# A change to a kernel

A Trainium2 kernel in raw Bass. Each change is traced through the code before it is run; then its result is given, and at the end why.

## The inputs

From the reference program:

~~~python
kernel_name = 'mk_perceiver_d1_seqx_r2_5db698'
~~~

The reference program's inputs, by name, type and shape:

~~~text
x: float32 [8, 128, 512]
ctx_1024: float32 [8, 2048, 512]
mask_BxS2_bk1: bool [8, 2048]
L0_xattn_Wq: float32 [512, 1024]
L0_xattn_Wkv: float32 [512, 2048]
L0_xattn_Wo: float32 [1024, 512]
L0_xattn_bo: float32 [512]
L0_attn_w_cq: float32 [512, 96]
L0_attn_g_qnorm: float32 [96]
L0_attn_w_dq_nope: float32 [96, 512]
L0_attn_w_dq_rope: float32 [96, 1024]
L0_attn_w_ckv: float32 [512, 32]
L0_attn_g_kvnorm: float32 [32]
L0_attn_w_dk_nope: float32 [32, 512]
L0_attn_w_dv: float32 [32, 512]
L0_attn_w_krope: float32 [512, 64]
L0_attn_w_imp: float32 [512, 1]
L0_attn_w_selk: float32 [512, 1536]
L0_attn_w_selv: float32 [512, 512]
L0_attn_w_wink: float32 [512, 1536]
L0_attn_w_winv: float32 [512, 512]
L0_attn_w_gate: float32 [512, 3]
L0_attn_w_proj: float32 [512, 512]
L0_ffn_Wq: float32 [512, 512]
L0_ffn_Wk_c: float32 [512, 128]
L0_ffn_Wv_c: float32 [512, 128]
L0_ffn_Wk: float32 [128, 512]
L0_ffn_Wv: float32 [128, 512]
L0_ffn_Wo: float32 [512, 512]
L0_ffn_W_shared_in: float32 [512, 2048]
L0_ffn_W_shared_out: float32 [1024, 512]
L0_ffn_W1_shared: float32 [512, 2048]
L0_ffn_W2_experts: float32 [8, 1024, 512]
L0_ffn_Wg_gate: float32 [512, 2]
L0_ffn_We_gate: float32 [512, 8]
L0_ffn_group_bias: float32 [2]
L0_ffn_expert_bias: float32 [8]
L0_ffn_norm1_w: float32 [512]
L0_ffn_norm2_w: float32 [512]
~~~

## The kernel

This version passes the check below. Parts that the changes do not touch are left out, as marked.

~~~python
from contextlib import ExitStack
import numpy as np
import concourse.bass as bass
from concourse import mybir
F32 = mybir.dt.float32
F32R = mybir.dt.float32r
I32 = mybir.dt.int32
U8 = mybir.dt.uint8
ALU = mybir.AluOpType
ACT = mybir.ActivationFunctionType
AX = mybir.AxisListType
P = 128
B = 8
D = 512
# ... lines 15 to 21 left out
BLK = 512
# ... lines 23 to 57 left out
def layernorm_(v, c, out, x, stats, col):
# ... lines 59 to 61 left out
    return v.tensor_scalar(out, x, col[:, 0:1], col[:, 3:4], ALU.subtract, ALU.mult)
# ... lines 63 to 66 left out
def stage_queries(nc, x, wq, wkv, ctx_t, ident, q_hi_d, q_lo_d, WKV, C, RAW):
    (W_hi, W_lo), (C_hi, C_lo) = WKV, C
    with ExitStack() as ctx:
        sb = lambda n, s, d=F32: ctx.enter_context(nc.sbuf_tensor("qa_" + n, s, d))
        sem = lambda n: ctx.enter_context(nc.semaphore("qa_" + n))
        QR = 3
        I = sb("ident", [P, P])
# ... lines 74 to 95 left out
        PIECES += [(W_hi[:, k], W_lo[:, k]) for k in range(KC)]
        PIECES += [tuple(flat(c[:, n]) for c in (C_hi, C_lo)) for n in range(2)]
        raw = lambda n: flat(RAW[:, n % 2])
        @block.sync
        def _(sp):
            def load(n):
                if n >= 2:
                    sp.wait_ge(lo_split, n - 1)
                if n < 2:
                    dst = RAW[:, n].rearrange("p k f -> p (k f)").rearrange("p (k f) -> p k f", k=2)
# ... lines 106 to 108 left out
                else:
                    sp.dma_start(RAW[:, n % 2], ctx_t[n - 2 - KC]).then_inc(raw_in[n % 2], 16)
# ... lines 111 to 135 left out
        def _(g):
            for n, (hi, lo) in enumerate(PIECES):
                g.wait_ge(hi_split, n + 1)
                g.tensor_tensor(lo, raw(n), hi.bitcast(F32), ALU.subtract).then_inc(lo_split, 1)
        @block.vector
        def _(v):
            c = Chain(v, vchain, 0, 0)
            for hb in range(2):
# ... lines 144 to 150 left out
                for b in bs:
                    v.tensor_scalar(X[:, b], X[:, b], mom[:, b, 0:1], rs[:, 1, b:b + 1], ALU.subtract, ALU.mult).then_inc(normed, 1)
                for b in bs:
                    v.wait_ge(xt_hi, b + 1)
                    t_ = slice(b * P, (b + 1) * P)
                    v.tensor_tensor(XT_lo[:, :, t_], ps_t[:, b % 2].rearrange("p (k f) -> p k f", k=KC), XT_hi[:, :, t_].bitcast(F32),
                                    ALU.subtract).then_inc(xt_lo, 1)
            for n in range(NQ):
                v.wait_ge(hi_done, n + 1)
                v.tensor_tensor(QL_[:, n % QR, :], ps_q[:, n % 2, :], QH[:, n % QR, :].bitcast(F32), ALU.subtract).then_inc(lo_done, 1)
        @block.scalar
        def _(a):
            def split(n):
                a.wait_ge(raw_in[n % 2], 16 * (n // 2 + 1))
                a.copy(PIECES[n][0], raw(n)).then_inc(hi_split, 1)
            def turned_hi(b):
                a.wait_ge(turned, b + 1)
                a.copy(XT_hi[:, :, b * P:(b + 1) * P], ps_t[:, b % 2].rearrange("p (k f) -> p k f", k=KC)).then_inc(xt_hi, 1)
            split(0)
            split(1)
            for b in range(B):
                turned_hi(b)
            split(2)
            split(3)
            for n in range(NQ):
# ... lines 176 to 178 left out
                a.copy(QH[:, n % QR, :], ps_q[:, n % 2, :]).then_inc(hi_done, 1)
                if n in (0, 2, 4, 6):
                    split(4 + n // 2)
        @block.tensor
        def _(t_):
# ... lines 184 to 193 left out
            for n, (c, t) in enumerate(GROUPS):
# ... lines 195 to 203 left out
def stage_cross(nc, ctx_t, mask, q_hi_d, q_lo_d, o_t, WKV, C, RAW):
    (W_hi, W_lo), (C_hi, C_lo) = WKV, C
    with ExitStack() as ctx:
        sb = lambda n, s, d=F32: ctx.enter_context(nc.sbuf_tensor(n, s, d))
        sem = lambda n: ctx.enter_context(nc.semaphore(n))
# ... lines 209 to 258 left out
        def has_kv(s, last):
            return not (last and s >= SL - BS + KT)
        def has_split(s, last):
            return s % BS >= KT and not (last and s // BS + 2 >= SLB)
# ... lines 263 to 275 left out
        def _(sp):
            sp.dma_start(mask_u8[:], mask).then_inc(mask_in, 16)
            def load(i, m):
                at = i * (M // BLK) + (m // SLB) * (M // BLK) + m % (M // BLK)
                sp.dma_start(RAW[:, m % 2], ctx_t[bass.ds(at, 1)].rearrange("o p k f -> (o p) k f")).then_inc(raw_in[m % 2], 16)
# ... lines 281 to 295 left out
            def body(i, first, last):
                for s in range(SL):
                    S = i * SL + s
                    if s % BS == 0:
                        m = s // BS + 3
                        if not (last and m >= SLB) and not (first and m < 4):
# ... lines 302 to 306 left out
                    if s == SL // 2 and not last:
# ... lines 308 to 317 left out
        def _(g):
# ... lines 319 to 325 left out
            def group_steps(i, s, first):
                for n in after(s % SL, 3):
                    if n >= 0 or not first:
                        g.wait_ge(es_hi, 4 * i + n + 1)
                        g.tensor_tensor(ES_lo[:], ES[:, n % 2], ES_hi[:].bitcast(F32), ALU.subtract).then_inc(es_lo, 1)
# ... lines 331 to 346 left out
            def body(i, first, last):
                for s in range(SL):
                    S = i * SL + s
                    sums(i, s, first)
                    if has_split(s, last):
                        n, k = s // BS, s % BS - KT
                        g.wait_ge(chi_done, KC * (i * SLB + n) + k + 1)
                        g.tensor_tensor(C_lo[:, n % 2, k, :], RAW[:, n % 2, k, :], C_hi[:, n % 2, k, :].bitcast(F32),
                                        ALU.subtract).then_inc(clo_done, 1)
# ... lines 356 to 367 left out
        def _(a):
            def evac_hi(u, par, kind, n):
                a.wait_ge(proj_done, u + 1)
                a.copy(kv_slice(True, kind, n), ps_view(par, kind)).then_inc(kv_hi, 1)
            for u, (kind, n) in enumerate(AHEAD):
                evac_hi(u, u, kind, n)
            def group_steps(i, s, first):
                s %= SL
                for n in after(s, 2):
                    if n >= 0 or not first:
# ... lines 378 to 381 left out
                        a.copy(ES_hi[:], ES[:, n % 2]).then_inc(es_hi, 1)
                for n in after(s, 3):
                    if n >= 0 or not first:
# ... lines 385 to 389 left out
                        for hh in range(2):
                            a.copy(T1[hh * DH:(hh + 1) * DH], o4[0:DH, :, hh, 1, :]).then_inc(o_copied, 1)
                            a.copy(T2[hh * DH:(hh + 1) * DH], o4[DH:P, :, hh, 0, :]).then_inc(o_copied, 1)
            def body(i, first, last):
                for s in range(SL):
                    S = i * SL + s
                    if s and has_kv(s - 1, last) or s == 0 and not first:
# ... lines 397 to 406 left out
                    if has_split(s, last):
# ... lines 408 to 411 left out
                        a.copy(C_hi[:, n % 2, k, :], RAW[:, n % 2, k, :]).then_inc(chi_done, 1)
# ... lines 413 to 417 left out
        def _(v):
# ... lines 419 to 423 left out
            def evac_lo(kv, u, kind, n):
                v.wait_ge(kv_hi, kv + 1)
                v.tensor_tensor(kv_slice(False, kind, n), ps_view(u, kind), kv_slice(True, kind, n).bitcast(F32),
                                ALU.subtract).then_inc(p_free, 1)
            for u, (kind, n) in enumerate(AHEAD):
# ... lines 429 to 451 left out
            def body(i, first, last):
                for s in range(SL):
# ... lines 454 to 459 left out
                    if s and has_kv(s - 1, last) or s == 0 and not first:
# ... lines 461 to 469 left out
            def exp_lo(i, s):
                v.wait_ge(expd, i * SL + s + 1)
                v.tensor_tensor(E2[:, s % 2, :, 1, :], E[:, s % 2].rearrange("p (j q) -> p j q", j=GRP),
                                E2[:, s % 2, :, 0, :].bitcast(F32), ALU.subtract).then_inc(e_lo, 1)
# ... lines 474 to 479 left out
        def _(t):
            def project(kind, n, hf, cb, par):
                m = 0
                for k in range(KC):
                    for w, c in ((W_lo, C_hi), (W_hi, C_lo), (W_hi, C_hi)):
# ... lines 485 to 513 left out
            for u, (kind, n) in enumerate(AHEAD):
# ... lines 515 to 519 left out
            def body(i, first, last):
                for s in range(SL):
                    S = i * SL + s
                    hf, blk, GL, kt = place(s)
                    if s < 2 or has_kv(s - 2, last):
# ... lines 525 to 529 left out
                    for pr in range(2):
                        c = 2 * GL + pr
                        for n, (k_, q_) in enumerate(((K_lo, Q_hi), (K_hi, Q_lo), (K_hi, Q_hi))):
# ... lines 533 to 537 left out
                    if has_kv(s, last):
# ... lines 539 to 553 left out
GK, GV = G4 * QK, G4 * VH
NW = 2 * GK + 2 * GV
def round_weights(wts, RAW, g):
    at, out = 0, []
    for w, n in zip(wts, (GK, GK, GV, GV)):
        out.append((RAW[:, :, at:at + n], w.rearrange("(k p) n -> p k n", p=P)[:, :, bass.ds(g * n, n)]))
        at += n
    return out
def stage_front(nc, x, o_t, x1_d, wts, tables, keep, ROWS, prefetch):
# ... lines 563 to 565 left out
    with ExitStack() as ctx:
        sb = lambda n, s, d=F32: ctx.enter_context(nc.sbuf_tensor("t_" + n, s, d))
        I = sb("ident", [P, P])
# ... lines 569 to 590 left out
        bank = lambda n, w=512, rows=P: ps[0:rows, n * 512:n * 512 + w]
# ... lines 592 to 596 left out
        names = '''const_in wo_split_hi wo_split_lo vchain setup x_biased ot_hi ot_lo
            xo_done x1_done x_normed x_turned xt_hi xt_lo s3_done s3_copied nq_done nq_turned ck_turned nqt_copied
            gate_done gate_shifted gate_expd kr_done'''.split()
# ... lines 600 to 647 left out
        def _(g):
            g.memset(MEAN[:], 1.0 / P).then_inc(setup, 1)
            for b in range(B):
                par = b % 2
                g.wait_ge(ot_hi, b + 1)
                g.tensor_tensor(OT_lo[:, par], flat(OT[:, par]), OT_hi[:, par].bitcast(F32), ALU.subtract).then_inc(ot_lo, 1)
# ... lines 654 to 658 left out
        def _(a):
            def split(b):
                a.wait_ge(loaded[b % 2], 16 * (b // 2 + 1))
                if b >= 2:
                    a.wait_ge(xo_done, b - 1)
                a.copy(OT_hi[:, b % 2], flat(OT[:, b % 2])).then_inc(ot_hi, 1)
            split(0)
            for j in range(4):
                a.wait_ge(wo_in[j], 16)
                a.copy(flat(WO_hi[:, 2 * j:2 * j + 2]), flat(WO_raw[:, 2 * j:2 * j + 2])).then_inc(wo_split_hi, 1)
            split(1)
            for k in STEPS:
                if k + 2 < B:
                    split(k + 2)
                if 0 <= k - 1 < B:
                    b = k - 1
                    a.wait_ge(x_turned, b + 1)
                    a.copy(XT_hi[:, :, b * P:(b + 1) * P], bank(2 + b % 2).rearrange("p (k f) -> p k f", k=KC)).then_inc(xt_hi, 1)
# ... lines 677 to 679 left out
        def _(v):
            c = Chain(v, vchain, 0, 0)
            link = c.link
            for j in range(4):
                v.wait_ge(wo_split_hi, j + 1)
                v.tensor_tensor(flat(WO_lo[:, 2 * j:2 * j + 2]), flat(WO_raw[:, 2 * j:2 * j + 2]),
                                flat(WO_hi[:, 2 * j:2 * j + 2]).bitcast(F32), ALU.subtract).then_inc(wo_split_lo, 1)
            for k in STEPS:
# ... lines 688 to 699 left out
                if 0 <= k - 1 < B:
# ... lines 701 to 703 left out
                    v.tensor_tensor(XT_lo[:, :, s_], bank(2 + b % 2).rearrange("p (k f) -> p k f", k=KC), XT_hi[:, :, s_].bitcast(F32),
                                    ALU.subtract).then_inc(xt_lo, 1)
# ... lines 706 to 712 left out
            for r, s_ in enumerate((slice(0, QL), slice(QL, QL + KVL))):
# ... lines 714 to 717 left out
            for r, s_ in enumerate((slice(0, QL), slice(QL, QL + KVL))):
# ... lines 719 to 723 left out
            v.tensor_tensor(gs[:, 0], bank(6, 3 * B).rearrange("p (b g) -> p b g", b=B), ms[:, 0, 0:B].unsqueeze(2).broadcast_to([P, B, 3]),
                            ALU.subtract).then_inc(gate_shifted, 1)
# ... lines 726 to 742 left out
        def _(t):
            for k in STEPS:
# ... lines 745 to 754 left out
                            mm = t.matmul(bank(b % 2), o[:, b % 2, kk * P:(kk + 1) * P], w[:, kk, :], start=n == 0, stop=n == 23)
                            n += 1
                    mm.then_inc(xo_done, 1)
                if 0 <= k - 1 < B:
                    b = k - 1
                    if b == 0:
                        t.wait_ge(ident_in, 16)
                    t.wait_ge(x_normed, b + 1)
                    if b >= 2:
                        t.wait_ge(xt_lo, b - 1)
                    for kk in range(KC):
                        mm = t.transpose(bank(2 + b % 2)[:, kk * P:(kk + 1) * P], XN[:, b % 2, kk * P:(kk + 1) * P], I[:])
                    mm.then_inc(x_turned, 1)
                if 0 <= k - 2 < B:
                    b = k - 2
                    if b == 0:
                        t.wait_ge(const_in, 16 * NC)
                        t.wait_ge(setup, 1)
                    t.wait_ge(xt_lo, b + 1)
                    if b >= 2:
                        t.wait_ge(s3_copied, b - 1)
                    for kk in range(KC):
                        for n, xt in enumerate((XT_lo, XT_hi)):
                            mm = t.matmul(bank(4 + b % 2, NS), xt[:, kk, b * P:(b + 1) * P].bitcast(F32), WS[:, kk, :],
                                          start=kk == 0 and n == 0, stop=kk == KC - 1 and n == 1)
                    mm.then_inc(s3_done, 1)
            t.wait_ge(s3_copied, B)
            t.matmul(bank(6, 3 * B), MEAN[:], S3[:, :, NS - 3:NS], start=True, stop=True).then_inc(gate_done, 1)
            for n, (o, s_, w) in enumerate(((0, slice(0, QL), QL), (2, slice(QL, QL + KVL), KVL))):
                t.wait_ge(nq_done, n + 1)
                for b in range(B):
                    mm = t.transpose(ps[0:w, o * 512 + b * P:o * 512 + (b + 1) * P], NQ[:, b, s_], I[:])
                mm.then_inc((nq_turned, ck_turned)[n], 1)
def stage_attend(nc, wts, tables, keep, O2, RAW):
    w_dqn, w_dqr, w_dkn, w_dv, w_selk, w_selv, w_wink, w_winv = wts
    ident, rope, causal = tables
    XT_hi, XT_lo, NQT, CKT, KRT, GATE = keep
    with ExitStack() as ctx:
        sb = lambda n, s, d=F32: ctx.enter_context(nc.sbuf_tensor("a_" + n, s, d))
        PARTS = ((0, GK), (GK, 2 * GK), (2 * GK, NW))
        I = sb("ident", [P, P])
        ROPE_T = sb("rope", [P, 2, ROPE])
        CAUSAL = sb("causal", [P, 3, P])
        W_hi = sb("w_hi", [P, KC, NW], F32R)
        W_lo = sb("w_lo", [P, KC, NW], F32R)
        DQK = sb("dqk", [P, GK])
        DQ, DK = DQK[0:QL, :], DQK[QL:QL + KVL, 0:2 * GV]
        K1_, KS_, KW_, Q_ = range(4)
        T4 = sb("t4", [P, B, 4, G4, QK])
        V3 = sb("v3", [P, B, 3, G4, VH])
        QT = sb("qt", [QK, 2, G4, P])
        K3T = sb("k3t", [QK, 2, G4, 3, P])
        S = sb("s", [P, 3, 12, P])
        PT = sb("pt", [P, 12, P])
        R = flat(PT[:]).rearrange("p (a n d) -> p a n d", a=2, n=12)
        mx = sb("mx", [P, 2, 12])
        rec = sb("rec", [P, 2, 12])
        ps = ctx.enter_context(nc.psum_tensor("a_ps", [P, 8 * 512], F32))
        bank = lambda n, w=512, rows=P: ps[0:rows, n * 512:n * 512 + w]
        sem = lambda n: ctx.enter_context(nc.semaphore("a_" + n))
        const_in, w_in, dq_in, w_hi_done, w_lo_done, kr_set = (sem(n) for n in
            ("const_in", "w_in", "dq_in", "w_hi_done", "w_lo_done", "kr_set"))
        vchain = sem("vchain")
        ks_done, kw_done, vv_done, q_done = sem("ks_done"), sem("kw_done"), sem("vv_done"), sem("q_done")
        ks_copied, kw_copied, vv_copied, q_copied, roped = sem("ks_copied"), sem("kw_copied"), sem("vv_copied"), sem("q_copied"), sem("roped")
        ring_done, ring_copied = sem("ring_done"), sem("ring_copied")
        s_done, s_read, s_maxed, s_shifted, s_expd, rec_done, s_scaled, pv_done, o_read = (sem(n) for n in
# ... lines 822 to 827 stand in the diff
        index = {u: n for n, u in enumerate(RING)}
        def copied(eng, g, u):
            eng.wait_ge(ring_copied, len(RING) * g + index[u] + 1)
        def ring_copy(a, g, u):
            kind, b, n = u
            src = bank(4 + index[u] % 3)
            a.wait_ge(ring_done, len(RING) * g + index[u] + 1)
            if kind == "p":
                if b > 0:
                    a.wait_ge(pv_done, B * g + b)
                a.copy(flat(PT[:, 4 * n:4 * n + 4]), src).then_inc(ring_copied, 1)
            else:
                dst = QT[:, b % 2] if n == Q_ else K3T[:, b % 2, :, n, :]
                a.copy(dst, src[0:QK].rearrange("p (h f) -> p h f", h=G4)).then_inc(ring_copied, 1)
        def rounds(eng, body):
            body(0, True, False)
            with eng.Fori(1, NR - 1) as g:
                body(g, False, False)
            body(NR - 1, False, True)
        @block.sync
        def _(sp):
            def load_w(g):
                for dst, src in round_weights((w_selk, w_wink, w_selv, w_winv), RAW, g):
                    sp.dma_start(dst, src).then_inc(w_in, 16)
            def load_dq(g):
                sp.dma_start(DQ[:, 0:GV], w_dqn[:, bass.ds(g * GV, GV)]).then_inc(dq_in, 16)
                sp.dma_start(DQ[:, GV:GK], w_dqr[:, bass.ds(g * 2 * GV, 2 * GV)]).then_inc(dq_in, 16)
                sp.dma_start(DK[:, 0:GV], w_dkn[:, bass.ds(g * GV, GV)]).then_inc(dq_in, 16)
                sp.dma_start(DK[:, GV:], w_dv[:, bass.ds(g * GV, GV)]).then_inc(dq_in, 16)
            load_dq(0)
            for dst, src in ((I[:], ident), (ROPE_T[:], rope), (CAUSAL[:], causal)):
                sp.dma_start(dst, src).then_inc(const_in, 16)
            def body(g, first, last):
                if not last:
                    sp.wait_ge(w_lo_done, 3 * (g + 1))
                    load_w(g + 1)
                    sp.wait_ge(vv_done, B * (g + 1))
                    load_dq(g + 1)
            rounds(sp, body)
        @block.gpsimd
        def _(g_):
            for b in range(B):
                g_.tensor_copy(T4[:, b, K1_, :, NOPE:], KRT[:, b:b + 1, :].broadcast_to([P, G4, ROPE])).then_inc(kr_set, 1)
            def body(g, first, last):
                each = lambda t: t.unsqueeze(2).broadcast_to([P, 12, P])
                for k in range(B + 2):
                    if k >= 2:
                        b = k - 2
                        g_.wait_ge(rec_done, B * g + b + 1)
                        g_.tensor_tensor(S[:, b % 3], S[:, b % 3], each(rec[:, b % 2]), ALU.mult).then_inc(s_scaled, 1)
                    if k < B:
                        g_.wait_ge(s_maxed, B * g + k + 1)
                        g_.tensor_tensor(S[:, k % 3], S[:, k % 3], each(mx[:, k % 2]), ALU.subtract).then_inc(s_shifted, 1)
# ... lines 881 to 892 stand in the diff
                a.wait_ge(kw_done, B * g + b + 1)
                a.copy(T4[:, b, KW_].rearrange("p h d -> p (h d)"), bank(2 + b % 2, GK)).then_inc(kw_copied, 1)
            def body(g, first, last):
                for b in range(B):
                    if first or b >= LAGB:
                        copy_keys(g, b)
                    a.wait_ge(vv_done, B * g + b + 1)
                    vb = bank(4 + b % 2)
# ... lines 901 to 908 stand in the diff
                            ring_copy(a, g, u)
                    if 1 <= k <= B:
# ... lines 911 to 927 stand in the diff
                link = c.link
                for b in range(B):
                    v.wait_ge(q_done, B * g + b + 1)
                    v.tensor_copy(T4[:, b, Q_, :, 0:NOPE], heads(bank(6 + b % 2, GV), G4)).then_inc(q_copied, 1)
                    v.tensor_copy(T4[:, b, Q_, :, NOPE:], heads(bank(6 + b % 2, GK)[:, GV:], G4)).then_inc(q_copied, 1)
                    v.wait_ge(q_copied, 2 * (B * g + b + 1))
                    v.wait_ge(kw_copied, B * g + b + 1)
                    x_ = T4[:, b, KS_:Q_ + 1].rearrange("p t h d -> p (t h) d")[:, :, NOPE:]
                    H_ = ROPE // 2
                    v.tensor_tensor(R[:, 0], x_, ROPE_T[:, 0:1, :].broadcast_to([P, 12, ROPE]), ALU.mult)
# ... lines 938 to 945 stand in the diff
                        v.wait_ge(s_expd, B * g + b + 1)
                        link(v.tensor_reduce(rec[:, b % 2], S[:, b % 3], AX.X, ALU.add))
                        link(v.reciprocal(rec[:, b % 2], rec[:, b % 2]))
                        r4 = rec[:, b % 2].rearrange("p (h i) -> p h i", i=3)
                        v.tensor_tensor(r4, r4, GATE[:, b:b + 1, :].broadcast_to([P, 4, 3]), ALU.mult).then_inc(rec_done, 1)
                    if k < B:
                        b = k
                        v.wait_ge(s_done, B * g + b + 1)
                        v.tensor_tensor(S[:, b % 3].rearrange("p (a i) f -> p a (i f)", a=4),
                                        ps[:, 0:4 * 512].rearrange("p (a f) -> p a f", a=4)[:, :, 0:3 * P],
                                        flat(CAUSAL[:]).unsqueeze(1).broadcast_to([P, 4, 3 * P]), ALU.add).then_inc(s_read, 1)
                        v.wait_ge(s_read, B * g + b + 1)
                        v.tensor_reduce(mx[:, b % 2], S[:, b % 3], AX.X, ALU.max).then_inc(s_maxed, 1)
                    if k >= LAGB:
# ... lines 960 to 965 stand in the diff
        def _(t):
            def dense(out, b, w0, w1):
                n = 0
                for k in range(KC):
                    for x_, w in ((XT_lo, W_hi), (XT_hi, W_lo), (XT_hi, W_hi)):
                        mm = t.matmul(out, x_[:, k, b * P:(b + 1) * P], w[:, k, w0:w1], start=n == 0, stop=n == 3 * KC - 1)
                        n += 1
                return mm
            def keys(g, b):
                if b >= 2:
                    t.wait_ge(ks_copied, B * g + b - 1)
                if isinstance(g, int) and g == 0 and b == 0:
                    t.wait_ge(w_lo_done, 1)
                dense(bank(b % 2, GK), b, 0, GK).then_inc(ks_done, 1)
                if isinstance(g, int) and g == 0 and b == 0:
                    t.wait_ge(w_lo_done, 2)
                if b >= 2:
                    t.wait_ge(kw_copied, B * g + b - 1)
                dense(bank(2 + b % 2, GK), b, GK, 2 * GK).then_inc(kw_done, 1)
            def body(g, first, last):
                for b in range(B):
                    tok = slice(b * P, (b + 1) * P)
                    if first or b >= LAGB:
                        keys(g, b)
                    if b == 0:
                        t.wait_ge(dq_in, 64 * (g + 1))
                    if b >= 2:
                        t.wait_ge(q_copied, 2 * (B * g + b - 1))
                    t.matmul(bank(6 + b % 2, GK), NQT[:, tok], DQ[:], start=True, stop=True).then_inc(q_done, 1)
                    if b >= 2:
                        t.wait_ge(vv_copied, 4 * (B * g + b - 1))
                    if b == 0:
# ... lines 998 to 1012 stand in the diff
                            mm.then_inc(ring_done, 1)
                    if k >= LAGB:
                        b = k - LAGB
                        t.wait_ge(s_scaled, B * g + b + 1)
                        for n in range(3):
                            u = ("p", b, n)
                            ring_free(g, u)
                            for j in range(4):
                                mm = t.transpose(bank(4 + index[u] % 3)[:, j * P:(j + 1) * P], S[:, b % 3, 4 * n + j, :], I[:])
                            mm.then_inc(ring_done, 1)
                    if k < B:
                        copied(t, g, ("turn", k, Q_))
                        if k:
                            t.wait_ge(s_read, B * g + k)
                        for j in range(G4):
                            mm = t.matmul(bank(j, 3 * P), QT[:, k % 2, j, :], K3T[:, k % 2, j].rearrange("p a f -> p (a f)"),
                                          start=True, stop=True)
                        mm.then_inc(s_done, 1)
# ... lines 1031 to 1036 stand in the diff
                            j, i = divmod(n, 3)
                            mm = t.matmul(bank(7, P)[j * VH:(j + 1) * VH], V3[:, b, i, j, :], PT[:, n, :],
                                          start=i == 0, stop=i == 2, skip_group_check=True)
                        mm.then_inc(pv_done, 1)
                    if k >= B and not last:
                        if k == B:
                            t.wait_ge(w_lo_done, 3 * (g + 2))
                            t.wait_ge(s_read, B * (g + 1))
                        keys(g + 1, k - B)
                t.wait_ge(s_read, B * (g + 1))
                t.wait_ge(o_read, B * (g + 1))
            def ring_free(g, u):
                n = index[u]
                if n >= 3:
                    copied(t, g, RING[n - 3])
            rounds(t, body)
def stage_project(nc, x1_d, x2_d, w_proj, ident, ROWS, XT_hi, XT_lo):
    with ExitStack() as ctx:
        sb = lambda n, s, d=F32: ctx.enter_context(nc.sbuf_tensor("p_" + n, s, d))
        I = sb("ident", [P, P])
        W_raw = sb("w_raw", [P, KC, D])
        W_hi = sb("w_hi", [P, KC, D], F32R)
        W_lo = sb("w_lo", [P, KC, D], F32R)
        OT_hi = sb("ot_hi", [P, 4, D], F32R)
        OT_lo = sb("ot_lo", [P, 4, D], F32R)
        X1 = sb("x1", [P, B, D])
        X2 = sb("x2", [P, 4, D])
        stats = sb("stats", [P, 6])
        mom = sb("mom", [P, B, 2])
        rs = sb("rs", [P, 3, 2])
        ps = ctx.enter_context(nc.psum_tensor("p_ps", [P, 8 * 512], F32))
        bank = lambda n: ps[:, n * 512:(n + 1) * 512]
        sem = lambda n: ctx.enter_context(nc.semaphore("p_" + n))
        ident_in, w_in, w_hi_done, w_lo_done, vchain = (sem(n) for n in ("ident_in", "w_in", "w_hi_done", "w_lo_done", "vchain"))
        x1_in = [sem(f"x1_in{b}") for b in range(B)]
        x2_out = [sem(f"x2_out{n}") for n in range(4)]
        ot_hi, ot_lo, y_done, x2_done, normed, x_turned, xt_hi, xt_lo = (sem(n) for n in
            ("ot_hi_done", "ot_lo_done", "y_done", "x2_done", "normed", "x_turned", "xt_hi", "xt_lo"))
        block = ctx.enter_context(nc.Block())
        HB = B // 2
        STEPS = range(HB + 2)
        pair = lambda k: range(2 * k, 2 * k + 2) if 0 <= k < HB else ()
        @block.sync
        def _(sp):
            sp.dma_start(I[:], ident).then_inc(ident_in, 16)
            sp.dma_start(W_raw[:], w_proj.rearrange("(k p) n -> p k n", p=P)).then_inc(w_in, 16)
            for b in range(B):
                sp.dma_start(X1[:, b], x1_d[b]).then_inc(x1_in[b], 16)
            for b in range(B):
                sp.wait_ge(x2_done, b + 1)
                sp.dma_start(x2_d[b], X2[:, b % 4]).then_inc(x2_out[b % 4], 16)
            for n in range(4):
                sp.wait_ge(x2_out[n], 16 * B // 4)
        @block.scalar
        def _(a):
            a.wait_ge(w_in, 16)
            a.copy(flat(W_hi[:]), flat(W_raw[:])).then_inc(w_hi_done, 1)
            for k in STEPS:
                for b in pair(k):
                    if b >= 4:
                        a.wait_ge(y_done, b - 3)
                    a.copy(OT_hi[:, b % 4], ROWS[:, b]).then_inc(ot_hi, 1)
                for b in pair(k - 2):
                    a.wait_ge(x_turned, b + 1)
                    a.copy(XT_hi[:, :, b * P:(b + 1) * P], bank(6 + b % 2).rearrange("p (k f) -> p k f", k=KC)).then_inc(xt_hi, 1)
        @block.vector
        def _(v):
            c = Chain(v, vchain, 0, 0)
            v.wait_ge(w_hi_done, 1)
            v.tensor_tensor(flat(W_lo[:]), flat(W_raw[:]), flat(W_hi[:]).bitcast(F32), ALU.subtract).then_inc(w_lo_done, 1)
            for k in STEPS:
                for b in pair(k):
                    v.wait_ge(ot_hi, b + 1)
                    v.tensor_tensor(OT_lo[:, b % 4], ROWS[:, b], OT_hi[:, b % 4].bitcast(F32), ALU.subtract).then_inc(ot_lo, 1)
# ... lines 1111 to 1122 left out
                for b in pair(k - 1):
                    v.tensor_scalar(ROWS[:, b], X2[:, b % 4], mom[:, b, 0:1], rs[:, 1, b % 2:b % 2 + 1], ALU.subtract, ALU.mult
                                    ).then_inc(normed, 1)
                for b in pair(k - 2):
                    v.wait_ge(xt_hi, b + 1)
                    s_ = slice(b * P, (b + 1) * P)
                    v.tensor_tensor(XT_lo[:, :, s_], bank(6 + b % 2).rearrange("p (k f) -> p k f", k=KC), XT_hi[:, :, s_].bitcast(F32),
                                    ALU.subtract).then_inc(xt_lo, 1)
            v.wait_ge(xt_lo, B)
        @block.tensor
        def _(t):
# ... lines 1134 to 1138 left out
            for k in STEPS:
                for b in pair(k - 1):
                    if b == 0:
                        t.wait_ge(w_lo_done, 1)
# ... lines 1143 to 1146 left out
                    for j in range(KC):
                        for o, w in ((OT_lo, W_hi), (OT_hi, W_lo), (OT_hi, W_hi)):
# ... lines 1149 to 1168 left out
def stage_ffn_attend(nc, wts, tables, ROWS, XT_hi, XT_lo, LG, prefetch):
    wq, wk_c, wv_c, wk, wv, wo, wg, we, g_bias, e_bias, norm1 = wts
    ident, rope_t = tables
    with ExitStack() as ctx:
# ... lines 1173 to 1175 left out
        I = sb("ident", [P, P])
# ... lines 1177 to 1182 left out
        RAW = sb("raw", [P, KC, D])
# ... lines 1184 to 1198 left out
        S = (sb("s", [P, H, P])[:], RAW[:].rearrange("p k (h f) -> p (k h) f", f=P), CT[:].rearrange("p a (h f) -> p (a h) f", f=P))
# ... lines 1200 to 1209 left out
        bank = lambda n, w=512: ps[:, n * 512:n * 512 + w]
        names = """const_in wc_in wq_in wkv_in wo_in wc_hi_done wc_lo_done wq_hi_done wq_lo_done swapped k_swapped vchain
            c_done ct_copied two_done multiplied roped v_done v_copied
            s_done maxed s_expd p_turned pt_copied pv_done scaled ot_hi ot_lo y_done y_read xf_done f_turned xt_hi xt_lo
            logits_done lt_copied logits_turned logits_read wg_hi_done wg_lo_done halved summed rec_done prefetched""".split()
        sems = {n: ctx.enter_context(nc.semaphore("g_" + n)) for n in names}
        (const_in, wc_in, wq_in, wkv_in, wo_in, wc_hi_done, wc_lo_done, wq_hi_done, wq_lo_done, swapped, k_swapped, vchain,
         c_done, ct_copied, two_done, multiplied, roped, v_done, v_copied,
# ... lines 1218 to 1220 left out
        UNITS = [(w, c, t) for w in ("q", "k") for c in range(KC) for t in range(2)]
# ... lines 1222 to 1229 left out
        def _(sp):
# ... lines 1231 to 1233 left out
            sp.dma_start(RAW[:], rows(wq)).then_inc(wq_in, 16)
# ... lines 1235 to 1245 left out
            sp.dma_start(RAW[:], rows(wo)).then_inc(wo_in, 16)
# ... lines 1247 to 1249 left out
        def _(g):
# ... lines 1251 to 1253 left out
            for u, (w, c, t) in enumerate(UNITS):
                g.wait_ge(multiplied, 2 * (u + 1))
                dst = (QT if w == "q" else KT_)[:, c, t * HALF:(t + 1) * HALF]
                g.tensor_tensor(dst, R[:, u % 2, 0], R[:, u % 2, 1], ALU.add).then_inc(roped, 1)
            g.wait_ge(wq_hi_done, 2)
            g.tensor_tensor(flat(WQ_lo[:]), flat(RAW[:]), flat(WQ_hi[:]).bitcast(F32), ALU.subtract).then_inc(wq_lo_done, 1)
# ... lines 1260 to 1270 left out
        def _(a):
            a.wait_ge(wc_in, 32)
            a.copy(flat(WC_hi[:]), flat(WC_raw[:])).then_inc(wc_hi_done, 1)
            a.wait_ge(wq_in, 16)
            a.copy(flat(WQ_hi[:]), flat(RAW[:])).then_inc(wq_hi_done, 1)
            for n in range(4):
                a.wait_ge(c_done, n + 1)
                a.copy(CT[:, n // 2, n % 2 * HALF:(n % 2 + 1) * HALF], bank(n)).then_inc(ct_copied, 1)
            a.wait_ge(const_in, 16 * NC)
            a.copy(flat(WG_hi[:]), flat(WG[:])).then_inc(wg_hi_done, 1)
            a.wait_ge(wo_in, 16)
            a.wait_ge(two_done, NU)
            a.copy(flat(WQ_hi[:]), flat(RAW[:])).then_inc(wq_hi_done, 1)
            for k in STEPS:
                if at(k - 2):
                    b = k - 2
                    for n in range(4):
# ... lines 1288 to 1290 left out
                        a.copy(flat(PT[:, 4 * n:4 * n + 4]), bank(5 - n % 2)).then_inc(pt_copied, 1)
# ... lines 1292 to 1300 left out
                for b in VALUES.get(k, ()):
                    a.wait_ge(v_done, b + 1)
                    a.copy(V[:, b], bank(4 + b % 4)).then_inc(v_copied, 1)
                if at(k - 2):
# ... lines 1305 to 1308 left out
                    a.copy(OT_hi[:], bank(6)).then_inc(ot_hi, 1)
                for b in TURNS.get(k, ()):
                    a.wait_ge(f_turned, b + 1)
                    a.copy(XT_hi[:, :, b * P:(b + 1) * P], bank(b % 4).rearrange("p (k f) -> p k f", k=KC)).then_inc(xt_hi, 1)
            for t in range(2):
                a.wait_ge(logits_done, t + 1)
                a.copy(LT[:, t * HALF:(t + 1) * HALF], bank(t)[0:NL]).then_inc(lt_copied, 1)
        @block.vector
        def _(v):
# ... lines 1318 to 1320 left out
            v.tensor_tensor(flat(WC_lo[:]), flat(WC_raw[:]), flat(WC_hi[:]).bitcast(F32), ALU.subtract).then_inc(wc_lo_done, 1)
            v.wait_ge(wq_hi_done, 1)
            v.tensor_tensor(flat(WQ_lo[:]), flat(RAW[:]), flat(WQ_hi[:]).bitcast(F32), ALU.subtract).then_inc(wq_lo_done, 1)
# ... lines 1324 to 1329 left out
            v.tensor_tensor(flat(WG_lo[:]), flat(WG[:]), flat(WG_hi[:]).bitcast(F32), ALU.subtract).then_inc(wg_lo_done, 1)
            for u in range(NU):
                v.wait_ge(two_done, u + 1)
                if u >= 2:
                    v.wait_ge(roped, u - 1)
# ... lines 1335 to 1338 left out
            for k in STEPS:
# ... lines 1340 to 1350 left out
                if at(k - 2):
                    v.wait_ge(ot_hi, k - 1)
                    v.tensor_tensor(OT_lo[:], bank(6), OT_hi[:].bitcast(F32), ALU.subtract).then_inc(ot_lo, 1)
# ... lines 1354 to 1359 left out
                for b in TURNS.get(k, ()):
                    s_ = slice(b * P, (b + 1) * P)
                    v.wait_ge(xt_hi, b + 1)
                    v.tensor_tensor(XT_lo[:, :, s_], bank(b % 4).rearrange("p (k f) -> p k f", k=KC), XT_hi[:, :, s_].bitcast(F32),
                                    ALU.subtract).then_inc(xt_lo, 1)
                if k in NORMS:
# ... lines 1366 to 1371 left out
                    for n, b in enumerate(bs):
# ... lines 1373 to 1379 left out
        def _(t_):
# ... lines 1381 to 1393 left out
            for u, (w, c, t) in enumerate(UNITS):
# ... lines 1395 to 1410 left out
            t_.wait_ge(roped, NU)
# ... lines 1412 to 1478 left out
GP = 4
def hidden_piece(w, RAW, j, q):
    dst = RAW[:, q].rearrange("p (s k f) -> p s k f", s=2, k=KC)
    rows = w.rearrange("(k p) n -> p k n", p=P)
    return [(dst[:, s], rows[:, :, s * HID + j * P:s * HID + (j + 1) * P]) for s in range(2)]
def stage_dense(nc, x2_d, xs_d, bs_d, ms_d, wts, order, norm2, ROWS, XT_hi, XT_lo, META, LG, RAW, out):
    w_in, w_out, w1, w2 = wts
    with ExitStack() as ctx:
        sb = lambda n, s, d=F32: ctx.enter_context(nc.sbuf_tensor("d_" + n, s, d))
        sem = lambda n: ctx.enter_context(nc.semaphore("d_" + n))
        HK = HID // P
        PW = 2 * D
        TH = TOK // 512
        EH = D // 2
        W_hi = sb("w_hi", [P, 2, GP, PW], F32R)
        W_lo = sb("w_lo", [P, 2, GP, PW], F32R)
# ... lines 1495 to 1506 left out
        BEFORE, TOKEN, EDGE, I = (ORDER[:, a:b] for a, b in ((0, P), (P, P + B), (P + B, P + 2 * B + 1), (P + 2 * B + 1, 2 * P + 2 * B + 1)))
# ... lines 1508 to 1510 left out
        G = flat(HS[:])[:, 2 * EPG * EPG * B:][:, 0:30 * B].rearrange("p (n b) -> p n b", b=B)
# ... lines 1512 to 1526 left out
        bank = lambda n: ps[:, n * 512:(n + 1) * 512]
        raw_in = [sem(f"raw_in{q}") for q in range(GP)]
        w_hi_done, w_lo_done = sem("w_hi_done"), sem("w_lo_done")
# ... lines 1530 to 1543 left out
        UNITS = [(p, o) for p in range(EPG) for o in range(2)]
# ... lines 1545 to 1556 left out
        def _(sp):
            def hidden_group(w, G, j):
                for q in range(GP):
                    sp.wait_ge(w_lo_done, GP * (G - 1) + q + 1)
                    for dst, src in hidden_piece(w, RAW, j + q, q):
                        sp.dma_start(dst, src).then_inc(raw_in[q], 16)
            def out_group(w, G):
                rows = w.rearrange("(k p) n -> p k n", p=P)
                for q in range(GP):
                    sp.wait_ge(w_lo_done, GP * (G - 1) + q + 1)
                    sp.dma_start(RAW[:, q].rearrange("p (k f) -> p k f", k=2), rows[:, 2 * q:2 * q + 2, :]).then_inc(raw_in[q], 16)
            def expert_group(u):
                p, o = UNITS[u]
                for q in range(GP):
                    sp.wait_ge(w_lo_done, GP * (u + 4) + q + 1)
                    dst = RAW[:, q].rearrange("p (k g f) -> p k g f", k=2, g=GROUPS_E)
# ... lines 1573 to 1597 left out
        def _(g):
# ... lines 1599 to 1602 left out
            def split(G, r):
                for q in range(GP):
                    g.wait_ge(raw_in[q], raw_value(G))
                    region_free(g, G, q)
                    g.tensor_tensor(W_hi[:, r, q], RAW[:, q], ZERO[:].broadcast_to([P, PW]), ALU.add).then_inc(w_hi_done, 1)
                    g.wait_ge(w_hi_done, GP * G + q + 1)
                    g.tensor_tensor(W_lo[:, r, q], RAW[:, q], W_hi[:, r, q].bitcast(F32), ALU.subtract).then_inc(w_lo_done, 1)
# ... lines 1610 to 1616 left out
            g.wait_ge(w_lo_done, GP)
            for G, r in ((1, A_), (2, B_), (3, A_)):
                split(G, r)
# ... lines 1620 to 1623 left out
            split(4, A_)
            for u in range(len(UNITS)):
                split(5 + u, (B_, A_)[u % 2])
# ... lines 1627 to 1643 left out
        def _(a):
            def branch(n0):
                with a.Fori(0, 2) as i:
                    for q in range(GP):
                        for t in range(TH):
# ... lines 1649 to 1652 left out
                            a.copy(HT_hi[:, bass.ds(GP * i + q, 1), t * 512:(t + 1) * 512].rearrange("p o f -> p (o f)"), HS[:, t]).then_inc(h_hi, 1)
            for q in range(GP):
                a.copy(W_hi[:, A_, q], RAW[:, q]).then_inc(w_hi_done, 1)
# ... lines 1656 to 1658 left out
            for j in range(B):
                a.wait_ge(xs_turned, j + 1)
                a.copy(XT_hi[:, :, j * P:(j + 1) * P], bank(j % 2).rearrange("p (k f) -> p k f", k=KC)).then_inc(xs_hi, 1)
# ... lines 1662 to 1665 left out
            a.copy(HB_hi.rearrange("p k (o f) -> p k o f", o=1), HT_hi[:].rearrange("p k (t f) -> p k t f", f=P)[:, :, bass.ds(edge, 1), :]
                   ).then_inc(hb_done, 1)
        @block.vector
        def _(v):
            c = Chain(v, vchain, 0, 0)
            link = c.link
            def route():
                L = lambda a, n=1: LG[:, a:a + n, :]
                each = lambda ap, n: ap.broadcast_to([P, n, B])
                T = lambda a, n=1: G[:, a:a + n, :]
                gmax, sel0, sel1, emax = T(0), T(1), SEL[:], T(3)
                d, e, ex, rs, p_, cnt = T(4, 6), T(10, EPG), T(14, 6), T(20, 2), T(22, EPG), T(26, EPG)
                over = lambda ap: ap.rearrange("p n b -> p b n")
                link(v.tensor_tensor(gmax, L(0), L(1), ALU.max))
                link(v.tensor_tensor(d[:, 0:2], L(0, 2), each(gmax, 2), ALU.subtract))
# ... lines 1681 to 1687 left out
                v.tensor_tensor(d[:, 2:6], e, each(emax, EPG), ALU.subtract).then_inc(g_shifted, 1)
# ... lines 1689 to 1702 left out
                for n, sel in enumerate((sel0, sel1)):
                    link(v.tensor_tensor(META[:, :, EPG * n:EPG * (n + 1)].rearrange("p b e -> p e b"), cnt, each(sel, EPG), ALU.mult))
            def tile(i, q, t, n):
# ... lines 1706 to 1709 left out
                h_ = (slice(None), bass.ds(GP * i + q, 1) if not isinstance(i, int) else slice(GP * i + q, GP * i + q + 1), slice(t * 512, (t + 1) * 512))
                v.tensor_tensor(HT_lo[h_].rearrange("p o f -> p (o f)"), HS[:, t], HT_hi[h_].bitcast(F32).rearrange("p o f -> p (o f)"),
                                ALU.subtract).then_inc(h_lo, 1)
            def place():
# ... lines 1714 to 1717 left out
                link(v.tensor_tensor(PA[:], TOKEN, rank, ALU.subtract))
                link(v.tensor_tensor(PB[:], rank, PA[:], ALU.subtract))
# ... lines 1720 to 1722 left out
            def steer():
                link(v.tensor_scalar(SIDE[:], EDGE, N0[:], None, ALU.is_ge))
                link(v.tensor_tensor(EDGES[:], SIDE[:, 1:], SIDE[:, 0:B], ALU.subtract))
# ... lines 1726 to 1730 left out
            def slot_weights():
# ... lines 1732 to 1735 left out
                link(v.tensor_tensor(WT[:], w1_, w0, ALU.subtract))
# ... lines 1737 to 1740 left out
            for q in range(GP):
                v.wait_ge(w_hi_done, q + 1)
                v.tensor_tensor(W_lo[:, A_, q], RAW[:, q], W_hi[:, A_, q].bitcast(F32), ALU.subtract).then_inc(w_lo_done, 1)
# ... lines 1744 to 1755 left out
            for b in range(B):
                v.wait_ge(out_done, b + 1)
                v.tensor_tensor(ROWS[:, b], bank(4 + b % 4), ROWS[:, b], ALU.add).then_inc(added, 1)
                for j in range(2 * b, min(2 * b + 2, B)):
                    v.wait_ge(xs_hi, j + 1)
                    v.tensor_tensor(XT_lo[:, :, j * P:(j + 1) * P], bank(j % 2).rearrange("p (k f) -> p k f", k=KC),
                                    XT_hi[:, :, j * P:(j + 1) * P].bitcast(F32), ALU.subtract).then_inc(xs_lo, 1)
# ... lines 1763 to 1790 left out
            for u, (p, o) in enumerate(UNITS):
                last = u == len(UNITS) - 1
                cols = slice(o * EH, (o + 1) * EH)
                for n, j in enumerate(SLOTS):
# ... lines 1795 to 1800 left out
                    if last and j >= H_:
# ... lines 1802 to 1804 left out
                    if last and j == B:
# ... lines 1806 to 1808 left out
        def _(t_):
# ... lines 1810 to 1817 left out
            def branch(n0, G0):
                def turn(i, first):
                    for q in range(GP):
                        t_.wait_ge(w_lo_done, GP * (G0 + i) + q + 1)
                        for t in range(TH):
# ... lines 1823 to 1825 left out
                            for s in range(2):
                                m = 0
                                for k in range(KC):
                                    at = slice((s * KC + k) * P, (s * KC + k + 1) * P)
                                    for w, x_ in ((W_lo, XT_hi), (W_hi, XT_lo), (W_hi, XT_hi)):
# ... lines 1831 to 1844 left out
            t_.wait_ge(w_lo_done, GP * 3)
            for b in range(B):
# ... lines 1847 to 1851 left out
                for k in range(HK):
                    for h, w in ((HT_lo, W_hi), (HT_hi, W_lo), (HT_hi, W_hi)):
# ... lines 1854 to 1869 left out
            for u in range(len(UNITS)):
                r = (B_, A_)[u % 2]
                t_.wait_ge(w_lo_done, GP * (6 + u))
                for n, j in enumerate(SLOTS):
# ... lines 1874 to 1881 left out
                    for k in range(HK):
                        pair = lambda w: w[:, r, k // 2].rearrange("p (k g f) -> p k g f", k=2, g=GROUPS_E)[:, k % 2]
                        if j < B:
                            h_hi_, h_lo_ = (h[:, k, j * P:(j + 1) * P] for h in (HT_hi, HT_lo))
                            w_hi_, w_lo_ = (pair(w)[:, bass.ds(side, 1), :].rearrange("p o f -> p (o f)") for w in (W_hi, W_lo))
                        else:
                            h_hi_, h_lo_ = HB_hi[:, k, :], HB_lo[:, k, :]
                            w_hi_, w_lo_ = (pair(w)[:, 1, :] for w in (W_hi, W_lo))
# ... lines 1890 to 1899 left out
def program(nc, x, ctx_t, mask, ident, rope, causal, rope_t, order, wq, wkv, front, attend, w_proj, ffn, dense, norm2, out):
# ... lines 1901 to 1909 left out
    with ExitStack() as ctx:
# ... lines 1911 to 1913 left out
        RAW = sb("raw", [P, 2, KC, BLK])
        stage_queries(nc, x, wq, wkv, ctx_t, ident, q_hi, q_lo, WKV, C, RAW)
        stage_cross(nc, ctx_t, mask, q_hi, q_lo, o_t, WKV, C, RAW)
# ... lines 1917 to 1943 left out
def tables():
# ... lines 1945 to 1949 left out
    pairs = lambda a, b: np.tile(np.stack([a, b], 2).reshape(P, HF).T, (P // HF, 1))
# ... lines 1951 to 1954 left out
    order = np.concatenate([np.triu(np.ones((P, P)), 1), np.arange(TOK).reshape(B, P).T,
# ... lines 1956 to 1977 left out
~~~

## The check

Each version is built for the chip and then run in the instruction-level simulator with its race detector on. The run must end, and the outputs must be finite and agree with the reference within bounds. A version can fail by a data race, a semaphore race, a deadlock, NaN or inf, wrong values, a read of memory that it has not written, or a refusal by the build. The simulator fills memory that was never written with NaN and refuses most reads of bytes that still belong to an earlier tile.

## Change 1, to the kernel above

~~~diff
--- before.py
+++ after.py
@@ -822,6 +822,7 @@
             ("s_done", "s_read", "s_maxed", "s_shifted", "s_expd", "rec_done", "s_scaled", "pv_done", "o_read"))
         block = ctx.enter_context(nc.Block())
         LAGB = 3
+        SPLIT_AT = {2: 0, 4: 1, 6: 2}
         STEPS = range(B + LAGB)
         RING = [u for k in STEPS for u in ([("turn", k, T) for T in range(4)] if k < B else []) +
                 ([("p", k - LAGB, n) for n in range(3)] if k >= LAGB else [])]
@@ -881,12 +882,13 @@
             rounds(g_, body)
         @block.scalar
         def _(a):
-            def split(n):
-                if not isinstance(n, int) or n > 1:
+            def split(n, m):
+                c0, c1 = PARTS[m]
+                if m == 0 and (not isinstance(n, int) or n > 1):
                     a.wait_ge(w_in, 64 * (n - 1))
-                for c0, c1 in PARTS:
-                    a.copy(W_hi[:, :, c0:c1], RAW[:, :, c0:c1]).then_inc(w_hi_done, 1)
-            split(1)
+                a.copy(W_hi[:, :, c0:c1], RAW[:, :, c0:c1]).then_inc(w_hi_done, 1)
+            for m in range(3):
+                split(1, m)
             def copy_keys(g, b):
                 a.wait_ge(ks_done, B * g + b + 1)
                 a.copy(T4[:, b, KS_].rearrange("p h d -> p (h d)"), bank(b % 2, GK)).then_inc(ks_copied, 1)
@@ -901,8 +903,6 @@
                     for n, at in ((1, 0), (2, GV), (0, 3 * GV)):
                         a.copy(V3[:, b, n], heads(vb[:, at:at + GV], G4)).then_inc(vv_copied, 1)
                     a.copy(T4[:, b, K1_, :, 0:NOPE], heads(vb[:, 2 * GV:3 * GV], G4)).then_inc(vv_copied, 1)
-                if not last:
-                    split(g + 2)
                 for k in STEPS:
                     for u in RING:
                         if u[1] == (k if u[0] == "turn" else k - LAGB):
@@ -911,17 +911,20 @@
                         b = k - 1
                         a.wait_ge(s_shifted, B * g + b + 1)
                         a.activation(flat(S[:, b % 3]), flat(S[:, b % 3]), ACT.Exp, scale=QK ** -0.5).then_inc(s_expd, 1)
+                    if k in SPLIT_AT and not last:
+                        split(g + 2, SPLIT_AT[k])
                     if k >= B and not last:
                         copy_keys(g + 1, k - B)
             rounds(a, body)
         @block.vector
         def _(v):
-            def split(n):
-                for m, (c0, c1) in enumerate(PARTS):
-                    v.wait_ge(w_hi_done, 3 * (n - 1) + m + 1)
-                    v.tensor_tensor(W_lo[:, :, c0:c1], RAW[:, :, c0:c1], W_hi[:, :, c0:c1].bitcast(F32), ALU.subtract
-                                    ).then_inc(w_lo_done, 1)
-            split(1)
+            def split(n, m):
+                c0, c1 = PARTS[m]
+                v.wait_ge(w_hi_done, 3 * (n - 1) + m + 1)
+                v.tensor_tensor(W_lo[:, :, c0:c1], RAW[:, :, c0:c1], W_hi[:, :, c0:c1].bitcast(F32), ALU.subtract
+                                ).then_inc(w_lo_done, 1)
+            for m in range(3):
+                split(1, m)
             v.wait_ge(const_in, 48)
             def body(g, first, last):
                 c = Chain(v, vchain, g, 3 * B)
@@ -938,8 +941,6 @@
                     link(v.tensor_tensor(R[:, 1], x_, ROPE_T[:, 1:2, :].broadcast_to([P, 12, ROPE]), ALU.mult))
                     v.tensor_tensor(x_[:, :, 0:H_], R[:, 0, :, 0:H_], R[:, 1, :, H_:], ALU.add)
                     v.tensor_tensor(x_[:, :, H_:], R[:, 0, :, H_:], R[:, 1, :, 0:H_], ALU.add).then_inc(roped, 1)
-                if not last:
-                    split(g + 2)
                 for k in STEPS:
                     if 0 <= k - 2 < B:
                         b = k - 2
@@ -960,6 +961,8 @@
                         b = k - LAGB
                         v.wait_ge(pv_done, B * g + b + 1)
                         v.tensor_copy(O2[:, b, bass.ds(g * P, P)], bank(7, P)).then_inc(o_read, 1)
+                    if k in SPLIT_AT and not last:
+                        split(g + 2, SPLIT_AT[k])
                 c.end()
             rounds(v, body)
         @block.tensor
@@ -998,15 +1001,20 @@
                         t.wait_ge(w_lo_done, 3 * (g + 1))
                     dense(bank(4 + b % 2, 2 * GV), b, 2 * GK, NW)
                     t.matmul(bank(4 + b % 2)[:, 2 * GV:], CKT[:, tok], DK[:], start=True, stop=True).then_inc(vv_done, 1)
-                t.wait_ge(vv_copied, 4 * B * (g + 1))
-                t.wait_ge(roped, B * (g + 1))
                 if first:
                     t.wait_ge(const_in, 48)
                     t.wait_ge(kr_set, B)
                 for k in STEPS:
                     if k < B:
+                        t.wait_ge(roped, B * g + k + 1)
                         for T in range(4):
                             u = ("turn", k, T)
+                            if k == 0 and T == 0:
+                                t.wait_ge(vv_copied, 4 * (B * g + B - 1))
+                            if k == 0 and T == 1:
+                                t.wait_ge(vv_copied, 4 * B * (g + 1))
+                            if k == 0 and T == 2:
+                                t.wait_ge(q_copied, 2 * (B * g + B - 1))
                             ring_free(g, u)
                             for j in range(G4):
                                 mm = t.transpose(bank(4 + index[u] % 3, 512, QK)[:, j * P:(j + 1) * P], T4[:, k, T, j, :], I[:])
@@ -1031,6 +1039,8 @@
                     if k >= LAGB:
                         b = k - LAGB
                         copied(t, g, ("p", b, 2))
+                        if b == 0:
+                            t.wait_ge(q_copied, 2 * B * (g + 1))
                         if b:
                             t.wait_ge(o_read, B * g + b)
                         for n in range(12):
~~~

### Trace

1. Hunks in order.
 - Constants: `SPLIT_AT = {2: 0, 4: 1, 6: 2}` maps a step to a weight part.
 - Scalar: `split(n, m)` copies one part RAW to W_hi, increments w_hi_done, and waits on w_in only for m == 0. The prologue calls it three times. The call before STEPS is removed, and one per step at k = 2, 4, 6 is added after the Exp.
 - Vector: the same for W_lo and w_lo_done. The call before STEPS moves to the end of steps 2, 4, 6.
 - Tensor: the full waits on vv_copied and roped before STEPS go. Added are roped per k, vv_copied at k=0 T=0 and T=1, q_copied at T=2 (banks 4, 5, 6), and q_copied before the first PV matmul (bank 7).

2. Split counts. In round g=0, scalar calls split(2, 0), which waits w_in 64. `load_w(1)` issues four DMAs of 16, giving exactly 64. Parts 1 and 2 follow in the same queue at k=4 and 6. Vector waits w_hi_done 3*(2-1)+m+1 = 4, 5, 6. Scalar had made 3 in the prologue and makes the 4th, 5th and 6th at the same steps. For g=1, the waits are w_in 128 and w_hi_done 7, 8, 9. In the last round `not last` stops both sides, and sp loads nothing. The prologue has n=1, an int, so no w_in wait, as before. Counts agree.

3. Can W_hi or W_lo be overwritten while the PE still reads them? Readers in round g are `keys(g, b)` and the dense at columns 2*GK..NW, all before `vv_done`. Scalar has waited `vv_done, B * g + b + 1` for b=7 before its STEPS loop, so every dense matmul has completed; the Trainium skill states that matmuls start and complete in program order. Vector's W_lo write follows w_hi_done of the new part, hence the same point. The next reader is `keys(g + 1, 0)` at k=8, after `w_lo_done, 3 * (g + 2)`, which needs all three parts. Body g+1 at b == 0 asks the same value.

4. RAW. sp overwrites it in round g+1 after w_lo_done 3*(g+2), reached only when vector finishes part 2 at k=6 of round g. Each W_lo part waited for its W_hi part, so scalar's reads are over too. Nothing overlaps.

5. Does a split inside the steps create a cycle?
 - k=2: vector first waits s_expd for b=0 and s_done for b=2, then w_hi_done. Scalar reaches its split after four turn copies of k=2 and Exp of b=1. That Exp needs s_shifted of b=1, from gpsimd's k=1, which needs s_maxed of b=1, made in vector's k=1. Nothing needs vector beyond k=2's own work.
 - k=4: scalar's ring copies include p b=1, waiting pv_done of b=0. Exp of b=3 needs gpsimd k=3, hence rec_done b=1 and s_maxed b=3, both from vector k=3. Vector before its split waits pv_done b=1. Tensor needs copied p(1,2) from scalar ahead of its split, and o_read 1 from vector k=3.
 - k=6: Exp of b=5 needs rec_done b=3 and s_maxed b=5, from vector k=5. PV of b=3 needs o_read 3, from k=5.
 - k=8: tensor's w_lo_done wait needs vector k=6, which never needs tensor k=8. No cycle.

6. Banks at k=0. RING indices 0, 1, 2, 3 land in banks 4, 5, 6, 4.
 - Bank 4 last held vv of b=6. The wait 4*(8g+7) covers b=0..6 at four copies each; for g=0 that is 28.
 - Bank 5 held b=7. The wait is 32.
 - Bank 6 held q of b=6. q_copied 2*(8g+7)=14 covers both copies of b=6.
 - T=3 reuses bank 4 through `copied(t, g, RING[n - 3])`.
 - Bank 7 held q of b=7. Ring units never use it. The first PV, at k=3, waits q_copied 16.
 Each of these semaphores has one incrementing engine, so no other increment can stand in.

7. Banks 0 to 3. The first scores write all four, and the removed roped wait had covered kw_copied of b=7. Is that read still ordered? Tensor waited vv_copied 4*B*(g+1) at T=1. Scalar issues copy_keys(g, 7) before the vv copies of b=7, and the ScalarE queue is strict FIFO by the Trainium skill's page on PSUM. `copied(t, g, ("turn", 0, Q_))` comes later still on that queue. The b=7 reads of banks 1 and 3, and the b=6 reads of 0 and 2, precede the scores.

8. Operands of the early transposes. Turn k reads T4[:, k, 0..3].
 - K1_ NOPE columns come from scalar. At k=0 T=0 the 28th vv copy covers b=0; from T=1 on all eight are covered, so k=1..7 is safe.
 - K1_ rope columns: kr_set B in the first round.
 - KS_, KW_, Q_: roped B*g+k+1 follows vector's waits on kw_copied and q_copied for that b. The KS_ copy precedes the KW_ copy on scalar. Last trip k=7 waits 8 for g=0, the old value. Vector meanwhile writes T4 of other b, disjoint columns.

9. R is a view of PT: `R = flat(PT[:])`. Rope for b=5..7 may now run while tensor is in STEPS. Can scalar's first PT copy, p(0,0) at k=3, hit R in use? Before it comes ring_done of p(0,0), after s_scaled 1, after rec_done 1. Vector issues rec_done 1 in its k=2, after the whole rope loop. Rope's last two adds carry one roped increment, and rec_done sits on a later DVE op. The Trainium skill warns that DRAIN is not a visibility fence for same-engine read-after-write; here the concern is finished reads of R. Those are also tied down: p(0,0) is transposed after the k=3 turns, giving roped 4, and rec_done covers the remaining five-to-eight ropes. Between them stand s_done and s_read waits, then two `link`s. The s_read wait is for a vector op issued after the last rope add in the in-order queue, so those reads are over.

10. R in the next round. Rope of g+1 writes PT only after vector took pv_done of b=7 at k=10, so PE reads of PT are finished. Chain links per round remain 8 rope + 16 reciprocal = 24 = 3*B; the split adds none.

11. Cross-round T4 and remaining banks. copy_keys(g+1, 0..2) at k=8..10 writes T4 rows whose turns ended by k=2, behind ks_done. Tensor's tail waits on s_read and o_read stay, so q of b=1 in bank 7 and vv in 4 and 5 begin after the ring's last copies.

12. Legality. The split operands are the old ones. New waits are affine in g, the same form as `4 * (B * g + b - 1)` already there. No new allocation. `SPLIT_AT` is defined before the engine functions.

13. Weighing. No race, cycle or wrong count remained. The riskiest new overlap is rope's scratch R against the first PT copy, closed by `g_.wait_ge(rec_done, B * g + b + 1)` since that increment follows every rope on vector. Next is bank 7, closed by `t.wait_ge(q_copied, 2 * B * (g + 1))`. The forecast is a pass.

Verdict before the run: it passes the check (chance of passing: 90 in 100).

### Result

The version passed the check. It also gave the right result on a Trainium2 chip.

## Why change 1 passed

A near version failed with a data race:

~~~text
PsumBankConflict: PSUM bank conflict (core 0): PE WRITE(a_ps) and the earlier DVE READ(a_ps) both use PSUM bank 6, partitions 0-31, and nothing orders them: the earlier instruction is DVE instruction #2016 and engine PE is only synchronized with DVE instructions through #2010.
Prior Instruction I-21236 : DVE TensorCopy out=[dt.float32@a_t4_set+10400:[[12288, 128], [96, 4], [1, 64]]] in=[dt.float32@a_ps_set+3200:[[4096, 128], [1, 256]]]  update:S[a_q_copied]++1
[cut]
~~~

From that version to this one:

~~~diff
--- before.py
+++ after.py
@@ -1014,4 +1014,6 @@
                             if k == 0 and T == 1:
                                 t.wait_ge(vv_copied, 4 * B * (g + 1))
+                            if k == 0 and T == 2:
+                                t.wait_ge(q_copied, 2 * (B * g + B - 1))
                             ring_free(g, u)
                             for j in range(G4):
@@ -1038,4 +1040,6 @@
                         b = k - LAGB
                         copied(t, g, ("p", b, 2))
+                        if b == 0:
+                            t.wait_ge(q_copied, 2 * B * (g + 1))
                         if b:
                             t.wait_ge(o_read, B * g + b)
@@ -1045,6 +1049,4 @@
                                           start=i == 0, stop=i == 2, skip_group_check=True)
                         mm.then_inc(pv_done, 1)
-                    if k == B - 1:
-                        t.wait_ge(q_copied, 2 * B * (g + 1))
                     if k >= B and not last:
                         if k == B:
~~~

The change removes the full `roped` wait before the steps. That wait had also covered vector's reads of the query banks, because `roped` for a token block follows both of its `q_copied` copies. With only `t.wait_ge(roped, B * g + k + 1)`, the first turn transposes start when block 0 is roped, while vector may still be copying block 6's queries out of bank 6.

The third turn unit (T == 2) has ring index 2, so it writes bank `4 + index[u] % 3` = 6. `ring_free` waits on nothing for the first three units. The line that keeps this right is `t.wait_ge(q_copied, 2 * (B * g + B - 1))`, 14 in round 0, which is both copies of blocks 0 to 6.

The near version lacks that line. Inside its steps it waits on `q_copied` only at `k == B - 1`, long after the first write, and the wait in the earlier loop, `t.wait_ge(q_copied, 2 * (B * g + b - 1))`, covers no block past 5. Its message names a PE write against a DVE read in bank 6. Source offset 3200 is 6*512+128, and destination 10400 is 6*1536+3*384+32. That is block 6's second copy, the last one the new wait counts.

The rule that two engines on one bank and quadrant must be ordered comes from the message and from the Trainium skill's page on PSUM. The bank 7 wait before the first PV matmul moved earlier too. Whether the near version had a fault there too is not shown by its message.

The trace in hindsight. The forecast was right. Step 6 decided it: it put the T == 2 write in bank 6 and matched it with 14 increments of `q_copied`, the access the near version's message names. Recounted, its 28, 32, 14 and 16 hold, as do the 24 chain links of step 10 and the split counts of steps 2 and 5. The pass settles, for the simulator, the doubts about R against the first PT copy, the split inside the steps and the score banks. The separate chip run gave the right result. Step 10, and the links named in step 9, lean on `Chain`, whose definition is among the left-out lines.

To carry over. When one full wait before a loop is split into per-step waits, list each PSUM bank that the old wait also protected, and check that the first write to each bank comes after a wait that covers every earlier reader's copies.
